# Peeling the first trips of the engine loops and dropping waits for zero or less

A Trainium2 kernel in raw Bass, reviewed for correctness before it was run.

## The reference

~~~python
import numpy as np
import jax
import jax.numpy as jnp
def _softmax(x, axis=-1):
    return jax.nn.softmax(x, axis=axis)
def _gelu(x):
    return jax.nn.gelu(x, approximate=True)
def _silu(x):
    return jax.nn.silu(x)
def _sigmoid(x):
    return jax.nn.sigmoid(x)
def _layernorm(x, axis=-1, eps=1e-05):
    m = jnp.mean(x, axis=axis, keepdims=True)
    v = jnp.var(x, axis=axis, keepdims=True)
    return (x - m) / jnp.sqrt(v + eps)
def _scatter_add(tgt, idx, src, axis=0):
    return tgt.at[idx].add(src)
def _segment_sum(src, seg, n):
    return jax.ops.segment_sum(src, seg, n)
kernel_name = 'mk_metaformer_d1_conv_nchw256_r4_f57372'
def setup_inputs(seed: int=0):
    np.random.seed(seed)
    _w = jnp.asarray
    def _rec_inputs():
        import jax
        import jax.numpy as jnp
        _gk = jax.random.key(seed)
        x = -7.109e-05 + 0.9999 * jax.random.normal(jax.random.fold_in(_gk, 1), (16, 64, 32, 32), jnp.float32)
        return x
    x = _rec_inputs()
    def _L0_conv_setup():
        import jax, jax.numpy as jnp
        import numpy as np
        B, C, H, W_ = (16, 64, 32, 32)
        key = jax.random.key(seed)
        k1, k2 = jax.random.split(key)
        x = jax.random.normal(k1, (B, C, H, W_), dtype=jnp.float32)
        Wm = jax.random.normal(k2, (C, C), dtype=jnp.float32) * (1.0 / np.sqrt(C))
        b = jnp.zeros((C,), dtype=jnp.float32)
        return {'x': x, 'W': Wm, 'b': b}
    _L0_conv_all = _L0_conv_setup()
    _L0_conv_in = {k: v for k, v in _L0_conv_all.items() if k in ('W', 'b')}
    del _L0_conv_all
    def _L0_ffn_setup():
        import math
        import jax, jax.numpy as jnp
        import numpy as np
        CAPACITY_FACTOR = 1.25
        key = jax.random.key(seed)
        ks = jax.random.split(key, 5)
        B, L, D, F, E = (8, 2048, 64, 256, 8)
        h = jax.random.normal(ks[0], (B, L, D), dtype=jnp.float32)
        gate_w = jax.random.normal(ks[1], (D, E), dtype=jnp.float32) * 0.02
        gate_b = jnp.zeros((E,), dtype=jnp.float32)
        w1 = jax.random.normal(ks[2], (E, D, F), dtype=jnp.float32) * (1.0 / math.sqrt(D))
        b1 = jnp.zeros((E, F), dtype=jnp.float32)
        w2 = jax.random.normal(ks[3], (E, F, D), dtype=jnp.float32) * (1.0 / math.sqrt(F))
        b2 = jnp.zeros((E, D), dtype=jnp.float32)
        return {'h': h, 'gate_w': gate_w, 'gate_b': gate_b, 'w1': w1, 'b1': b1, 'w2': w2, 'b2': b2}
    _L0_ffn_all = _L0_ffn_setup()
    _L0_ffn_in = {k: v for k, v in _L0_ffn_all.items() if k in ('gate_w', 'gate_b', 'w1', 'b1', 'w2', 'b2')}
    del _L0_ffn_all
    return {'x': x, 'L0_conv_W': _L0_conv_in['W'], 'L0_conv_b': _L0_conv_in['b'], 'L0_ffn_gate_w': _L0_ffn_in['gate_w'], 'L0_ffn_gate_b': _L0_ffn_in['gate_b'], 'L0_ffn_w1': _L0_ffn_in['w1'], 'L0_ffn_b1': _L0_ffn_in['b1'], 'L0_ffn_w2': _L0_ffn_in['w2'], 'L0_ffn_b2': _L0_ffn_in['b2']}
def reference(x, L0_conv_W, L0_conv_b, L0_ffn_gate_w, L0_ffn_gate_b, L0_ffn_w1, L0_ffn_b1, L0_ffn_w2, L0_ffn_b2):
    import jax
    import jax.numpy as jnp
    def _L0_conv_ref(x, W, b):
        import jax, jax.numpy as jnp
        import numpy as np
        B, C, H, W_ = (16, 64, 32, 32)
        cf = jnp.fft.fft2(x, axes=(-2, -1)).real.mean(axis=(-2, -1))
        cf = jax.nn.sigmoid(cf @ W.T + b)
        x_cft = x * cf[:, :, None, None]
        sf = jnp.fft.fft2(x.mean(axis=1, keepdims=True), axes=(-2, -1)).real.mean(axis=1)
        x_sft = x * sf[:, None, :, :]
        return x_cft + x_sft
    def _L0_ffn_ref(h, gate_w, gate_b, w1, b1, w2, b2):
        import math
        import jax, jax.numpy as jnp
        import numpy as np
        CAPACITY_FACTOR = 1.25
        B, L, D = h.shape
        E = gate_w.shape[1]
        T = B * L
        C = max(1, math.ceil(CAPACITY_FACTOR * T / E))
        x = h.reshape(T, D)
        logits = x @ gate_w + gate_b
        probs = jax.nn.softmax(logits, axis=-1)
        idx = jnp.argmax(probs, axis=-1)
        prb = jnp.take_along_axis(probs, idx[:, None], axis=1)[:, 0]
        one_hot = jax.nn.one_hot(idx, E, dtype=jnp.float32)
        pos = (jnp.cumsum(one_hot, axis=0) * one_hot).sum(-1).astype(jnp.int32) - 1
        kept = pos < C
        pos_safe = jnp.where(kept, pos, C)
        buf = jnp.zeros((E, C, D), dtype=h.dtype).at[idx, pos_safe].set(x, mode='drop')
        hmid = jax.nn.relu(jnp.einsum('ecd,edf->ecf', buf, w1) + b1[:, None, :])
        ybuf = jnp.einsum('ecf,efd->ecd', hmid, w2) + b2[:, None, :]
        pos_g = jnp.minimum(pos, C - 1)
        y_tok = ybuf[idx, pos_g] * (prb * kept)[:, None]
        y = y_tok.reshape(B, L, D)
        y = jnp.nan_to_num(y, nan=0.0, posinf=10000.0, neginf=-10000.0)
        return y
    def _gn(v, G=32, eps=1e-05):
        B_, C_, H_, W_ = v.shape
        g = v.reshape(B_, G, C_ // G, H_, W_)
        m = jnp.mean(g, axis=(2, 3, 4), keepdims=True)
        s = jnp.var(g, axis=(2, 3, 4), keepdims=True)
        return ((g - m) / jnp.sqrt(s + eps)).reshape(v.shape)
    def _ln_c(v, eps=1e-06):
        m = jnp.mean(v, axis=1, keepdims=True)
        s = jnp.var(v, axis=1, keepdims=True)
        return (v - m) / jnp.sqrt(s + eps)
    def _ln_t(v, eps=1e-05):
        m = jnp.mean(v, axis=-1, keepdims=True)
        s = jnp.var(v, axis=-1, keepdims=True)
        return (v - m) / jnp.sqrt(s + eps)
    def _to_tokens(v):
        B_, C_, H_, W_ = v.shape
        return v.reshape(B_, C_, H_ * W_).transpose(0, 2, 1)
    def _from_tokens(t, like):
        B_, C_, H_, W_ = like.shape
        return t.transpose(0, 2, 1).reshape(B_, C_, H_, W_)
    x = x + _L0_conv_ref(_ln_c(x), L0_conv_W, L0_conv_b)
    t = _to_tokens(x)
    t = t + _L0_ffn_ref(_ln_t(t), L0_ffn_gate_w, L0_ffn_gate_b, L0_ffn_w1, L0_ffn_b1, L0_ffn_w2, L0_ffn_b2)
    x = _from_tokens(t, x)
    return x
_drawn_inputs = setup_inputs
def setup_inputs(seed=0):
    import zlib
    import numpy as np
    out = dict(_drawn_inputs(seed))
    spreads = {'L0_conv_b': (0.0, 0.529),
     'L0_ffn_gate_b': (0.0, 0.1),
     'L0_ffn_b1': (0.0, 0.8),
     'L0_ffn_b2': (0.0, 0.8)}
    factors = {}
    for name, (base, spread) in spreads.items():
        noise = np.random.default_rng([zlib.crc32(name.encode()), seed]).standard_normal(out[name].shape)
        drawn = base * np.exp(spread * noise) if base else spread * noise
        out[name] = jnp.asarray(drawn.astype(out[name].dtype))
    for name, factor in factors.items():
        out[name] = (out[name] * factor).astype(out[name].dtype)
    return out
~~~

## The kernel before

This version passed the check below.

~~~python
import concourse.bass as bass
from concourse import mybir
from contextlib import ExitStack
NB, C, HW = 16, 64, 1024
P = 128
NG = NB // 2
TT = HW // P
S = 2 * TT
E, F = 8, 256
NTOK = NB * HW
CAP = -(-NTOK * 5 // (4 * E))
SLOTS = E * CAP
ROW = C + 2
ST = CAP // P
UT = 4
NU = ST // UT
YB = 5
SIDE = 32
RSQRT_SEED = float(0x5F3759DF)
class Group:
    def __init__(self, loop, offset):
        self.g = 2 * loop + offset
        self.u = offset % 2
        self.half = loop + offset // 2
def build(nc, x, conv_w, conv_b, gate_w, gate_b, w1, b1, w2, b2, const, dft, out):
    fp32, bf16, u32, i32 = mybir.dt.float32, mybir.dt.bfloat16, mybir.dt.uint32, mybir.dt.int32
    ALU, ACT, AX = mybir.AluOpType, mybir.ActivationFunctionType, mybir.AxisListType
    slot_rows = nc.dram_tensor("slot_rows", (SLOTS, ROW), fp32, kind="Internal").ap()
    token_out = nc.dram_tensor("token_out", (NTOK, C), fp32, kind="Internal").ap()
    x_rows = x.rearrange("b c h w -> (b c) (h w)")
    out_rows = out.rearrange("b c h w -> (b c) (h w)")
    with ExitStack() as ctx:
        def sb(name, shape, dt=fp32):
            return ctx.enter_context(nc.sbuf_tensor(name, shape, dt))
        def ps(name, shape):
            return ctx.enter_context(nc.psum_tensor(name, shape, fp32))
        def sem(name):
            return ctx.enter_context(nc.semaphore(name))
        kc = sb("kc", [P, const.shape[1]])
        at = 0
        views = []
        for width in (P, P, P, P, 2 * P, 4, P, P, S):
            views.append(kc[:, at:at + width])
            at += width
        ident, centre, before, ones, dft_rows, own_q, scan_keep, e_less_8, token_of = views
        dft_cols = sb("dft_cols", [S, 8, C])
        ones_row = ones[0:1, :]
        gw = sb("gw", [P, 2 * E])
        cgw = sb("cgw", [P, 2 * E])
        gb8 = sb("gb8", [P, E])
        gb = sb("gb", [P, 2, E, TT])
        cw = sb("cw", [C, C])
        cwT = sb("cwT", [C, C])
        cb = sb("cb", [1, P])
        b1r = sb("b1r", [2 * E, P])
        b1T = sb("b1T", [P, E, 2])
        b2b = sb("b2b", [P, E, C])
        w1s = [sb(f"w1s{i}", [P, F]) for i in range(2)]
        b1s = [sb(f"b1s{i}", [P, 2]) for i in range(2)]
        w2s = [sb(f"w2s{i}", [P, 2, C]) for i in range(2)]
        empty_row = sb("empty_row", [P, ST, ROW])
        zero_row = sb("zero_row", [P, S, C])
        x_in = [sb(f"x_in{i}", [P, HW]) for i in range(2)]
        sq1 = sb("sq1", [P, S, C])
        xn = sb("xn", [P, S, C])
        mix = sb("mix", [P, S, C])
        x1 = sb("x1", [P, S, C])
        x1_all = sb("x1_all", [P, NG, HW])
        x1T = sb("x1T", [P, HW])
        sq2 = sb("sq2", [P, S, C])
        vv = [sb(f"vv{i}", [P, S]) for i in range(2)]
        rstd = [sb(f"rstd{i}", [P, S]) for i in range(2)]
        nq = [sb(f"nq{i}", [P, S]) for i in range(2)]
        mean_n = sb("mean_n", [P, S])
        col = sb("col", [C, 2])
        colb = sb("colb", [C, 2, P])
        row_freq = sb("row_freq", [S, 2 * P, 4])
        cf_exp = sb("cf_exp", [P, P])
        cf_den = sb("cf_den", [P, P])
        cf = sb("cf", [P, P])
        sf_all = sb("sf_all", [P, 2, 4, TT])
        sf = sb("sf", [P, S])
        lg = sb("lg", [P, 2, E, TT])
        lgb = sb("lgb", [P, 2, E, TT])
        top = sb("top", [P, S])
        below = sb("below", [P, 2, E, TT])
        cand = sb("cand", [P, 2, E, TT])
        expo = sb("expo", [P, 2, E, TT])
        den = sb("den", [P, S])
        pick = sb("pick", [P, S])
        hot = sb("hot", [P, 2, E, TT])
        run = sb("run", [P, 2, E, TT])
        carry = sb("carry", [P, E])
        start = sb("start", [P, 2, E])
        place = sb("place", [P, 2, E, TT])
        own = sb("own", [P, 2, E, TT])
        rank = sb("rank", [P, S])
        slot_f = sb("slot_f", [P, S])
        over = sb("over", [P, S])
        token_f = sb("token_f", [P, S])
        rows = [sb(f"rows{i}", [P, S, ROW]) for i in range(2)]
        slots = [sb(f"slots{i}", [P, S], u32) for i in range(2)]
        slot_in = [sb(f"slot_in{i}", [P, ST, ROW]) for i in range(2)]
        packed = [sb(f"packed{i}", [P, ST, C]) for i in range(2)]
        xT = [sb(f"xT{i}", [P, 2 * P]) for i in range(2)]
        hid = [sb(f"hid{i}", [P, 2, 2, 2 * P]) for i in range(2)]
        y0 = sb("y0", [P, UT, C])
        bad = sb("bad", [P, UT, C])
        neg = sb("neg", [P, UT, C])
        pos = sb("pos", [P, UT, C])
        edge = sb("edge", [P, UT, C])
        wait_here = sb("wait_here", [P, 1])
        pool_zero = sb("pool_zero", [P, 1])
        pool_tick = sb("pool_tick", [P, 1])
        ys = [sb(f"ys{i}", [P, UT, C]) for i in range(YB)]
        y_in = [sb(f"y_in{i}", [P, 2, TT, C]) for i in range(2)]
        total = [sb(f"total{i}", [P, S, C]) for i in range(2)]
        o_sb = [sb(f"o_sb{i}", [P, HW]) for i in range(2)]
        psX = ps("psX", [P, HW])
        psC = ps("psC", [P, HW])
        psD = ps("psD", [P, HW])
        psT = ps("psT", [P, 512])
        psM = ps("psM", [P, 512])
        p_freq = psM[0:S, 0:2 * P]
        p_cf = psM[:, 0:P]
        p_col = psM[0:C, 256:258]
        p_sf = psM[:, 258:258 + C]
        p_base = psM[:, 322:322 + 2 * E]
        p_sum = psM[:, 338:338 + E]
        p_log = psM[:, 384:384 + P]
        const_in = sem("const_in")
        gw_zero = sem("gw_zero")
        zero_set = sem("zero_set")
        pool_ticked = sem("pool_ticked")
        weights_in = sem("weights_in")
        setup_mm = sem("setup_mm")
        setup_done = sem("setup_done")
        empty_set = sem("empty_set")
        slot_init = sem("slot_init")
        token_init = sem("token_init")
        x_loaded = [sem(f"x_loaded{i}") for i in range(2)]
        x_centred = sem("x_centred")
        x_turned = sem("x_turned")
        squared1 = sem("squared1")
        squared2 = sem("squared2")
        xn_done = sem("xn_done")
        mean_done = sem("mean_done")
        col_mm = sem("col_mm")
        col_done = sem("col_done")
        freq_mm = sem("freq_mm")
        freq_done = sem("freq_done")
        cf_mm = sem("cf_mm")
        cf_exp_done = sem("cf_exp_done")
        sf_mm = sem("sf_mm")
        sf_read = sem("sf_read")
        x1_done = sem("x1_done")
        x1_kept = sem("x1_kept")
        x1_turned = sem("x1_turned")
        x1T_done = sem("x1T_done")
        x1_centred = sem("x1_centred")
        logits_mm = sem("logits_mm")
        logits_read = sem("logits_read")
        below_done = sem("below_done")
        exp_done = sem("exp_done")
        numbered = sem("numbered")
        run_done = sem("run_done")
        base_mm = sem("base_mm")
        base_read = sem("base_read")
        rows_done = sem("rows_done")
        slots_done = sem("slots_done")
        rows_out = [sem(f"rows_out{i}") for i in range(2)]
        dve_step = sem("dve_step")
        slot_loaded = [sem(f"slot_loaded{i}") for i in range(2)]
        w_loaded = [sem(f"w_loaded{i}") for i in range(2)]
        packed_done = sem("packed_done")
        b1_set = sem("b1_set")
        slots_turned = sem("slots_turned")
        xT_done = sem("xT_done")
        hid_mm = sem("hid_mm")
        hid_done = sem("hid_done")
        y_mm = sem("y_mm")
        y_read = sem("y_read")
        y_done = sem("y_done")
        y_out = [sem(f"y_out{i}") for i in range(YB)]
        y_loaded = [sem(f"y_loaded{i}") for i in range(2)]
        total_done = sem("total_done")
        out_turned = sem("out_turned")
        out_copied = sem("out_copied")
        stored = [sem(f"stored{i}") for i in range(2)]
        N_CONST = 2 * 16
        N_WEIGHTS = 8 * 16
        N_SETUP = 3
        A_STEPS = 43
        DVE_SETUP = 6
        DVE_A_END = DVE_SETUP + NG * A_STEPS
        def each_group(engine, body):
            with engine.Fori(0, NG // 2) as k:
                for o in range(2):
                    body(Group(k, o))
        block = ctx.enter_context(nc.Block())
        @block.sync
        def _(sp):
            sp.dma_start(kc[:], const).then_inc(const_in, 16)
            sp.dma_start(dft_cols[:], dft.rearrange("k (a n) -> k a n", a=8)).then_inc(const_in, 16)
            for g in range(2):
                sp.dma_start(x_in[g][:], x_rows[g * P:(g + 1) * P, :]).then_inc(x_loaded[g], 16)
            sp.dma_start(gb8[:], gate_b.partition_broadcast(P)).then_inc(weights_in, 16)
            sp.dma_start(cw[:], conv_w).then_inc(weights_in, 16)
            for h in range(2):
                sp.dma_start(cb[0:1, h * C:(h + 1) * C],
                             conv_b.rearrange("(a n) -> a n", a=1)).then_inc(weights_in, 16)
            sp.dma_start(b1r[:], b1.rearrange("e (a f) -> (e a) f", a=2)).then_inc(weights_in, 16)
            sp.dma_start(b2b[:], b2.partition_broadcast(P)).then_inc(weights_in, 16)
            sp.wait_ge(gw_zero, 1)
            for h in range(2):
                sp.dma_start(gw[h * C:(h + 1) * C, h * E:(h + 1) * E], gate_w).then_inc(weights_in, 16)
            sp.wait_ge(empty_set, 2)
            for e in range(E):
                sp.dma_start(slot_rows[e * CAP:(e + 1) * CAP, :].rearrange("(p j) c -> p j c", p=P),
                             empty_row[:]).then_inc(slot_init, 16)
            for g in range(NG):
                sp.dma_start(token_out[g * S * P:(g + 1) * S * P, :].rearrange("(p j) c -> p j c", p=P),
                             zero_row[:]).then_inc(token_init, 16)
            with sp.Fori(0, NG // 2 - 1) as k:
                for u in range(2):
                    sp.wait_ge(x_turned, 2 * k + u + 1)
                    sp.dma_start(x_in[u][:], x_rows[bass.ds((2 * k + u + 2) * P, P), :]).then_inc(x_loaded[u], 16)
            def load_expert(k, u):
                e = 2 * k + u
                sp.dma_start(slot_in[u][:], slot_rows[bass.ds(e * CAP, CAP), :]
                             .rearrange("(p j) c -> p j c", p=P)).then_inc(slot_loaded[u], 16)
                w1e = w1[bass.ds(e, 1), :, :].rearrange("a d f -> (a d) f")
                for h in range(2):
                    sp.dma_start(w1s[u][h * C:(h + 1) * C, :], w1e).then_inc(w_loaded[u], 16)
                sp.dma_start(w2s[u][:], w2[bass.ds(e, 1), :, :]
                             .rearrange("a (h f) c -> (a f) h c", h=2)).then_inc(w_loaded[u], 16)
            for u in range(2):
                sp.wait_ge(rows_out[u], NG // 2 * S * 16)
            for u in range(2):
                load_expert(0, u)
            with sp.Fori(0, E // 2 - 1) as k:
                for u in range(2):
                    sp.wait_ge(y_mm, (2 * k + u + 1) * NU)
                    for b in range(YB):
                        sp.wait_ge(y_out[b], (2 * k + u + 1) * UT * 16)
                    load_expert(k + 1, u)
            def load_y(g, u):
                sp.dma_start(y_in[u][:], token_out[bass.ds(g * S * P, S * P), :]
                             .rearrange("(h p t) c -> p h t c", h=2, p=P)).then_inc(y_loaded[u], 16)
            for b in range(YB):
                sp.wait_ge(y_out[b], E * UT * 16)
            for u in range(2):
                load_y(u, u)
            with sp.Fori(0, NG // 2 - 1) as k:
                for u in range(2):
                    sp.wait_ge(total_done, 2 * k + u + 1)
                    load_y(2 * k + u + 2, u)
            for u in range(2):
                sp.wait_ge(stored[u], NG // 2 * 16)
        @block.gpsimd
        def _(pool):
            pool.wait_ge(zero_set, 1)
            pool.wait_ge(slot_init, E * 16)
            def tick():
                nc.gpsimd.tensor_tensor(pool_tick[:], pool_zero[:], pool_zero[:], ALU.add).then_inc(pool_ticked, 1)
            def dispatch(G):
                pool.wait_ge(pool_ticked, G.g)
                pool.wait_ge(slots_done, G.g + 1)
                pool.wait_ge(rows_done, G.g + 1)
                pool.wait_ge(numbered, G.g + 1)
                tick()
                for s in range(S):
                    pool.indirect_dma_start(
                        out=slot_rows, out_offset=bass.IndirectOffsetOnAxis(ap=slots[G.u][:, s:s + 1], axis=0),
                        in_=rows[G.u][:, s, :], in_offset=None,
                        bounds_check=SLOTS - 1, oob_is_err=False).then_inc(rows_out[G.u], 16)
            each_group(pool, dispatch)
            pool.wait_ge(token_init, NG * 16)
            with pool.Fori(0, E // 2) as k:
                for local in range(2 * NU):
                    u, j = local // NU, local % NU
                    pool.wait_ge(pool_ticked, 2 * NU * k + local + NG)
                    pool.wait_ge(y_done, 2 * NU * k + local + 1)
                    tick()
                    ids = slot_in[u][:].bitcast(u32)
                    for i in range(UT):
                        n = UT * j + i
                        pool.indirect_dma_start(
                            out=token_out, out_offset=bass.IndirectOffsetOnAxis(ap=ids[:, n, C + 1:C + 2], axis=0),
                            in_=ys[local % YB][:, i, :], in_offset=None,
                            bounds_check=NTOK - 1, oob_is_err=False).then_inc(y_out[local % YB], 16)
        @block.scalar
        def _(act):
            act.wait_ge(setup_mm, N_SETUP)
            nc.scalar.copy(cgw[:], psM[:, 0:2 * E]).then_inc(setup_done, 1)
            nc.scalar.copy(cwT[:], psM[0:C, 64:64 + C]).then_inc(setup_done, 1)
            nc.scalar.copy(b1T[:].rearrange("p e a -> p (e a)"), psM[:, 128:128 + 2 * E]).then_inc(setup_done, 1)
            def front(G):
                g = G.g
                act.wait_ge(x_centred, g + 1)
                nc.scalar.activation(sq1[:].rearrange("p s c -> p (s c)"), psC[:], ACT.Square).then_inc(squared1, 1)
                act.wait_ge(col_mm, g + 1)
                nc.scalar.copy(colb[:], p_col.unsqueeze(2).to_broadcast([C, 2, P])).then_inc(col_done, 1)
                act.wait_ge(freq_mm, g + 1)
                nc.scalar.copy(row_freq[:], p_freq.unsqueeze(2).to_broadcast([S, 2 * P, 4])).then_inc(freq_done, 1)
                act.wait_ge(cf_mm, g + 1)
                nc.scalar.activation(cf_exp[:], p_cf, ACT.Exp, scale=-1.0).then_inc(cf_exp_done, 1)
            def back(G):
                g, u = G.g, G.u
                for half in range(2):
                    act.wait_ge(x1_turned, 2 * g + half + 1)
                    nc.scalar.copy(x1T[:, 512 * half:512 * (half + 1)], psT[:]).then_inc(x1T_done, 1)
                nc.scalar.copy(x1_all[:, bass.ds(g, 1), :].rearrange("p a n -> p (a n)"),
                               x1[:].rearrange("p s c -> p (s c)")).then_inc(x1_kept, 1)
                act.wait_ge(x1_centred, g + 1)
                nc.scalar.activation(sq2[:].rearrange("p s c -> p (s c)"), psD[:], ACT.Square).then_inc(squared2, 1)
                act.wait_ge(below_done, g + 1)
                nc.scalar.activation(expo[:], below[:], ACT.Exp).then_inc(exp_done, 1)
            def a_group(G):
                front(G)
                back(G)
            each_group(act, a_group)
            def unit(k, local):
                n, e, w = 2 * NU * k + local, 2 * k + local // NU, local % 2
                act.wait_ge(hid_mm, n + 1)
                act.wait_ge(b1_set, e + 1)
                for half in range(2):
                    hidden = (psX, psC)[w][:].rearrange("p (a f n) -> p a f n", a=2, f=2)[:, :, half, :]
                    nc.scalar.activation(hid[w][:, half, :, :], hidden, ACT.Relu, bias=b1s[local // NU][:, half:half + 1]).then_inc(hid_done, 1)
            def turn(k, local):
                n, e, u, w = 2 * NU * k + local, 2 * k + local // NU, local // NU, local % 2
                if local % NU == 0:
                    act.wait_ge(slot_loaded[u], 16 * (k + 1))
                    if not isinstance(k, int) or k:
                        act.wait_ge(slots_turned, (e - 1) * NU)
                    nc.scalar.copy(packed[u][:], slot_in[u][:, :, 0:C]).then_inc(packed_done, 1)
                    nc.scalar.copy(b1s[u][:], b1T[:, bass.ds(e, 1), :].rearrange("p a b -> p (a b)")).then_inc(b1_set, 1)
                act.wait_ge(slots_turned, n + 1)
                nc.scalar.copy(xT[w][:], psT[:, 256 * w:256 * (w + 1)]).then_inc(xT_done, 1)
            turn(0, 0)
            turn(0, 1)
            def pair(k, last):
                for local in range(2 * NU):
                    unit(k, local)
                    if not last or local + 2 < 2 * NU:
                        turn(k + (local + 2) // (2 * NU), (local + 2) % (2 * NU))
            with act.Fori(0, E // 2 - 1) as k:
                pair(k, False)
            pair(E // 2 - 1, True)
            def c_group(G):
                act.wait_ge(out_turned, G.g + 1)
                nc.scalar.copy(o_sb[G.u][:].rearrange("q (p t) -> q t p", t=TT),
                               (psX, psC)[G.u][:].rearrange("q (t p) -> q t p", t=TT)).then_inc(out_copied, 1)
                act.wait_ge(out_copied, G.g + 1)
                act.dma_start(out_rows[bass.ds(G.g * P, P), :], o_sb[G.u][:]).then_inc(stored[G.u], 16)
            for g in range(2):
                c_group(Group(0, g))
            with act.Fori(1, NG // 2) as k:
                for o in range(2):
                    act.wait_ge(stored[o], k * 16)
                    c_group(Group(k, o))
        @block.vector
        def _(dve):
            nc.vector.memset(gw[:], 0.0).then_inc(gw_zero, 1)
            nc.vector.memset(zero_row[:], 0.0).then_inc(empty_set, 1)
            nc.vector.memset(empty_row[:], 1.0).then_inc(empty_set, 1)
            nc.vector.memset(pool_zero[:], 0.0).then_inc(zero_set, 1)
            nc.vector.memset(carry[:], 0.0).then_inc(dve_step, 1)
            dve.wait_ge(weights_in, N_WEIGHTS)
            nc.vector.tensor_copy(gb[:], gb8[:].unsqueeze(1).unsqueeze(3).to_broadcast([P, 2, E, TT])).then_inc(dve_step, 1)
            dve.wait_ge(const_in, N_CONST)
            nc.vector.tensor_copy(token_f[:], token_of).then_inc(dve_step, 1)
            dve.wait_ge(dve_step, 3)
            class Steps:
                def __init__(self, base):
                    self.base, self.n = base, 0
                def done(self, instruction):
                    instruction.then_inc(dve_step, 1)
                    self.n += 1
                    return self.n
                def wait(self, n):
                    dve.wait_ge(dve_step, self.base + n)
            def inverse_root(st, i, sums, eps):
                v, y, q = vv[i], rstd[i], nq[i]
                st.wait(sums)
                st.wait(st.done(nc.vector.tensor_scalar(v[:], v[:], 1.0 / C, eps, ALU.mult, ALU.add)))
                st.wait(st.done(nc.vector.tensor_scalar(y[:].bitcast(i32), v[:].bitcast(i32), -0.5, RSQRT_SEED,
                                                        ALU.mult, ALU.add)))
                for _ in range(3):
                    st.wait(st.done(nc.vector.tensor_tensor(q[:], y[:], y[:], ALU.mult)))
                    st.wait(st.done(nc.vector.scalar_tensor_tensor(q[:], q[:], -0.5, v[:], ALU.mult, ALU.mult)))
                    st.wait(st.done(nc.vector.scalar_tensor_tensor(y[:], q[:], 1.5, y[:], ALU.add, ALU.mult)))
            def over_c(tile):
                return tile[:].unsqueeze(2).to_broadcast([P, S, C])
            def thc(tile):
                return tile.rearrange("p (t h) c -> p t h c", h=2)
            def ht_e(tile):
                return tile[:].rearrange("p h e t -> p h t e")
            def th(tile):
                return tile[:].rearrange("p (t h) -> p h t", h=2)
            def over_e(tile):
                return th(tile).unsqueeze(2).to_broadcast([P, 2, E, TT])
            def front(G, st):
                g = G.g
                dve.wait_ge(squared1, g + 1)
                v = st.done(nc.vector.tensor_reduce(vv[0][:], sq1[:], AX.X, ALU.add))
                inverse_root(st, 0, v, 1e-6)
                nc.vector.tensor_tensor(xn[:], psC[:].rearrange("p (s c) -> p s c", c=C), over_c(rstd[0]),
                                        ALU.mult).then_inc(xn_done, 1)
                dve.wait_ge(xn_done, g + 1)
                nc.vector.tensor_reduce(mean_n[:], xn[:], AX.X, ALU.add).then_inc(mean_done, 1)
                dve.wait_ge(cf_exp_done, g + 1)
                st.wait(st.done(nc.vector.tensor_scalar(cf_den[:], cf_exp[:], 1.0, None, ALU.add)))
                st.wait(st.done(nc.vector.reciprocal(cf[:], cf_den[:])))
                dve.wait_ge(sf_mm, g + 1)
                nc.vector.tensor_tensor(
                    sf_all[:], p_sf.rearrange("p (h q t) -> p h q t", h=2, q=4),
                    own_q.unsqueeze(1).unsqueeze(3).to_broadcast([P, 2, 4, TT]), ALU.mult).then_inc(sf_read, 1)
                dve.wait_ge(sf_read, g + 1)
                st.wait(st.done(nc.vector.tensor_reduce(th(sf), sf_all[:].rearrange("p h q t -> p h t q"),
                                                        AX.X, ALU.add)))
                st.wait(st.done(nc.vector.tensor_tensor(
                    thc(mix[:]), cf[:].rearrange("p (h c) -> p h c", h=2).unsqueeze(1).to_broadcast([P, TT, 2, C]),
                    thc(over_c(sf)), ALU.add)))
                st.wait(st.done(nc.vector.tensor_tensor(mix[:], mix[:], xn[:], ALU.mult)))
                dve.wait_ge(x_turned, g + 1)
                dve.wait_ge(x1_kept, g)
                dve.wait_ge(x1_turned, 2 * g)
                nc.vector.tensor_tensor(x1[:], mix[:], psX[:].rearrange("p (s c) -> p s c", c=C),
                                        ALU.add).then_inc(x1_done, 1)
            def back(G, st):
                g, u = G.g, G.u
                dve.wait_ge(squared2, g + 1)
                v = st.done(nc.vector.tensor_reduce(vv[1][:], sq2[:], AX.X, ALU.add))
                inverse_root(st, 1, v, 1e-5)
                dve.wait_ge(rows_out[u], G.half * S * 16)
                nc.vector.tensor_tensor(rows[u][:, :, 0:C], psD[:].rearrange("p (s c) -> p s c", c=C),
                                        over_c(rstd[1]), ALU.mult).then_inc(rows_done, 1)
                nc.vector.tensor_copy(rows[u][:].bitcast(u32)[:, :, C + 1], token_f[:]).then_inc(numbered, 1)
                dve.wait_ge(numbered, g + 1)
                numbers = st.done(nc.vector.tensor_scalar(token_f[:], token_f[:], float(S * P), None, ALU.add))
                dve.wait_ge(logits_mm, g + 1)
                nc.vector.tensor_tensor(
                    lg[:].rearrange("p h e t -> p t h e"), p_log.rearrange("p (t h e) -> p t h e", t=TT, h=2),
                    rstd[1][:].rearrange("p (t h) -> p t h", h=2).unsqueeze(3).to_broadcast([P, TT, 2, E]),
                    ALU.mult).then_inc(logits_read, 1)
                dve.wait_ge(logits_read, g + 1)
                st.wait(st.done(nc.vector.tensor_tensor(lgb[:], lg[:], gb[:], ALU.add)))
                st.wait(st.done(nc.vector.tensor_reduce(th(top), ht_e(lgb), AX.X, ALU.max)))
                nc.vector.tensor_tensor(below[:], lgb[:], over_e(top), ALU.subtract).then_inc(below_done, 1)
                dve.wait_ge(below_done, g + 1)
                st.wait(st.done(nc.vector.scalar_tensor_tensor(
                    cand[:].rearrange("p h e t -> p (h e t)"), below[:].rearrange("p h e t -> p (h e t)"), 0.0,
                    e_less_8, ALU.is_equal, ALU.mult)))
                st.wait(st.done(nc.vector.tensor_reduce(th(pick), ht_e(cand), AX.X, ALU.min)))
                hot_n = st.done(nc.vector.tensor_tensor(hot[:], cand[:], over_e(pick), ALU.is_equal))
                st.wait(hot_n)
                nc.vector.tensor_tensor_scan(run[:].rearrange("p h e t -> p (h e t)"), scan_keep,
                                             hot[:].rearrange("p h e t -> p (h e t)"), 0.0,
                                             ALU.mult, ALU.add).then_inc(run_done, 1)
                dve.wait_ge(exp_done, g + 1)
                st.wait(st.done(nc.vector.tensor_reduce(th(den), ht_e(expo), AX.X, ALU.add)))
                prob = st.done(nc.vector.reciprocal(rows[u][:, :, C], den[:]))
                dve.wait_ge(base_mm, g + 1)
                st.wait(st.done(nc.vector.tensor_tensor(
                    start[:], p_base.rearrange("p (h e) -> p h e", h=2),
                    carry[:].unsqueeze(1).to_broadcast([P, 2, E]), ALU.add)))
                nc.vector.tensor_tensor(carry[:], carry[:], p_sum, ALU.add).then_inc(base_read, 1)
                st.wait(st.done(nc.vector.tensor_tensor(
                    place[:], run[:], start[:].unsqueeze(3).to_broadcast([P, 2, E, TT]), ALU.add)))
                st.wait(st.done(nc.vector.tensor_tensor(own[:], place[:], hot[:], ALU.mult)))
                st.wait(st.done(nc.vector.tensor_reduce(th(rank), ht_e(own), AX.X, ALU.add)))
                st.done(nc.vector.scalar_tensor_tensor(slot_f[:], pick[:], float(CAP), rank[:], ALU.mult, ALU.add))
                st.wait(st.done(nc.vector.tensor_scalar(over[:], rank[:], float(CAP), float(1 << 20),
                                                        ALU.is_gt, ALU.mult)))
                st.wait(prob)
                st.wait(numbers)
                nc.vector.scalar_tensor_tensor(slots[u][:], slot_f[:], float(E * CAP - 1), over[:], ALU.add,
                                               ALU.add).then_inc(slots_done, 1)
                dve.wait_ge(slots_done, g + 1)
                dve.wait_ge(base_read, g + 1)
            def a_group(G):
                st = Steps(3 + A_STEPS * G.g)
                front(G, st)
                back(G, st)
                assert st.n == A_STEPS, st.n
            each_group(dve, a_group)
            def unit(k, local):
                n, e, u, j, w, b = 2 * NU * k + local, 2 * k + local // NU, local // NU, local % NU, local % 2, local % YB
                y = ys[b]
                st = Steps(3 + A_STEPS * NG + Y_STEPS * n)
                dve.wait_ge(y_mm, n + 1)
                nc.vector.tensor_tensor(y0[:], psD[:, 512 * w:512 * w + UT * C].rearrange("p (i c) -> p i c", c=C),
                                        b2b[:, bass.ds(e, 1), :].to_broadcast([P, UT, C]),
                                        ALU.add).then_inc(y_read, 1)
                dve.wait_ge(y_read, n + 1)
                dve.wait_ge(y_out[b], (2 * k + u) * UT * 16)
                st.wait(st.done(nc.vector.tensor_tensor(
                    y[:], y0[:], slot_in[u][:, UT * j:UT * (j + 1), C:C + 1].to_broadcast([P, UT, C]), ALU.mult)))
                st.done(nc.vector.tensor_scalar(bad[:], y[:], 0.0, 0.0, ALU.mult, ALU.not_equal))
                st.done(nc.vector.tensor_scalar(neg[:], y[:], 0.0, -1e4, ALU.is_lt, ALU.mult))
                st.wait(st.done(nc.vector.tensor_scalar(pos[:], y[:], 0.0, 1e4, ALU.is_gt, ALU.mult)))
                edges = st.done(nc.vector.tensor_tensor(edge[:], neg[:], pos[:], ALU.add))
                st.wait(edges)
                nc.vector.memset(wait_here[:], 0.0)
                flat = "p i c -> p (i c)"
                nc.vector.copy_predicated(y[:].rearrange(flat), bad[:].bitcast(u32).rearrange(flat),
                                          edge[:].rearrange(flat)).then_inc(y_done, 1)
                dve.wait_ge(y_done, n + 1)
            Y_STEPS = 5
            with dve.Fori(0, E // 2) as k:
                for local in range(2 * NU):
                    unit(k, local)
            def c_group(G):
                dve.wait_ge(y_loaded[G.u], 16 * (G.half + 1))
                dve.wait_ge(out_turned, G.g - 1)
                nc.vector.tensor_tensor(
                    total[G.u][:].rearrange("p (t h) c -> p h t c", h=2),
                    x1_all[:, bass.ds(G.g, 1), :].rearrange("p a (t h c) -> p (a h) t c", t=TT, h=2),
                    y_in[G.u][:], ALU.add).then_inc(total_done, 1)
            for g in range(2):
                dve.wait_ge(y_loaded[g], 16)
                nc.vector.tensor_tensor(
                    total[g][:].rearrange("p (t h) c -> p h t c", h=2),
                    x1_all[:, g, :].rearrange("p (t h c) -> p h t c", t=TT, h=2),
                    y_in[g][:], ALU.add).then_inc(total_done, 1)
            with dve.Fori(1, NG // 2) as k:
                for o in range(2):
                    c_group(Group(k, o))
        @block.tensor
        def _(pe):
            pe.wait_ge(const_in, N_CONST)
            pe.wait_ge(weights_in, N_WEIGHTS)
            nc.tensor.matmul(psM[:, 0:2 * E], centre, gw[:], start=True, stop=True).then_inc(setup_mm, 1)
            nc.tensor.transpose(psM[0:C, 64:64 + C], cw[:], ident[0:C, 0:C]).then_inc(setup_mm, 1)
            nc.tensor.transpose(psM[:, 128:128 + 2 * E], b1r[:], ident[0:2 * E, 0:2 * E]).then_inc(setup_mm, 1)
            pe.wait_ge(setup_done, N_SETUP)
            def front(G):
                g, u = G.g, G.u
                xv = x_in[u][:].rearrange("q (p t) -> q t p", t=TT)
                pe.wait_ge(x_loaded[u], 16 * (G.half + 1))
                pe.wait_ge(xn_done, g)
                for t in range(TT):
                    last = nc.tensor.matmul(psC[:, t * P:(t + 1) * P], xv[:, t, :], centre, start=True, stop=True)
                last.then_inc(x_centred, 1)
                pe.wait_ge(x1_done, g)
                for t in range(TT):
                    last = nc.tensor.transpose(psX[:, t * P:(t + 1) * P], xv[:, t, :], ident)
                last.then_inc(x_turned, 1)
                pe.wait_ge(xn_done, g + 1)
                pe.wait_ge(base_read, g)
                for h in range(2):
                    last = nc.tensor.matmul(p_col[:, h:h + 1], xn[0:1, h, :], ones[0:1, 0:1], start=True, stop=True)
                last.then_inc(col_mm, 1)
                pe.wait_ge(mean_done, g + 1)
                pe.wait_ge(col_done, g + 1)
                nc.tensor.matmul(p_freq, mean_n[:], dft_rows, start=True, stop=True).then_inc(freq_mm, 1)
                pe.wait_ge(freq_done, g + 1)
                for h in range(2):
                    o = p_cf[:, h * C:(h + 1) * C]
                    nc.tensor.matmul(o, colb[:, h, :], cwT[:], start=True, stop=False)
                    last = nc.tensor.matmul(o, ones_row, cb[0:1, h * C:(h + 1) * C], start=False, stop=True)
                last.then_inc(cf_mm, 1)
                pe.wait_ge(cf_exp_done, g + 1)
                for a in range(8):
                    last = nc.tensor.matmul(p_sf, row_freq[:, a * 32:(a + 1) * 32, :].rearrange("k r q -> k (r q)"),
                                            dft_cols[:, a, :], start=(a == 0), stop=(a == 7))
                last.then_inc(sf_mm, 1)
            def back(G):
                g = G.g
                pe.wait_ge(x1_done, g + 1)
                for half in range(2):
                    pe.wait_ge(x1T_done, 2 * g + half)
                    for i in range(TT // 2):
                        t = half * TT // 2 + i
                        last = nc.tensor.transpose(psT[:, i * P:(i + 1) * P],
                                                   x1[:, 2 * t:2 * t + 2, :].rearrange("p s c -> p (s c)"), ident)
                    last.then_inc(x1_turned, 1)
                pe.wait_ge(x1T_done, 2 * g + 2)
                pe.wait_ge(rows_done, g)
                for t in range(TT):
                    last = nc.tensor.matmul(psD[:, t * P:(t + 1) * P], x1T[:, t * P:(t + 1) * P], centre,
                                            start=True, stop=True)
                last.then_inc(x1_centred, 1)
                pe.wait_ge(sf_read, g + 1)
                for t in range(TT):
                    last = nc.tensor.matmul(p_log[:, t * 2 * E:(t + 1) * 2 * E], x1T[:, t * P:(t + 1) * P], cgw[:],
                                            start=True, stop=True)
                last.then_inc(logits_mm, 1)
                pe.wait_ge(run_done, g + 1)
                pe.wait_ge(logits_read, g + 1)
                counts = run[:].rearrange("p h e t -> p (h e) t")[:, :, TT - 1]
                nc.tensor.matmul(p_base[:, 0:E], before, counts[:, 0:E], start=True, stop=True)
                nc.tensor.matmul(p_base[:, E:], before, counts[:, E:], start=True, stop=False)
                nc.tensor.matmul(p_base[:, E:], ones, counts[:, 0:E], start=False, stop=True)
                nc.tensor.matmul(p_sum, ones, counts[:, 0:E], start=True, stop=False)
                nc.tensor.matmul(p_sum, ones, counts[:, E:], start=False, stop=True).then_inc(base_mm, 1)
            def a_group(G):
                front(G)
                back(G)
            each_group(pe, a_group)
            def turn(k, local):
                n, u, j, w = 2 * NU * k + local, local // NU, local % NU, local % 2
                if j == 0:
                    pe.wait_ge(packed_done, 2 * k + u + 1)
                if not (isinstance(k, int) and k == 0 and local == 0):
                    pe.wait_ge(xT_done, n)
                for i in range(2):
                    s = UT * j + 2 * i
                    last = nc.tensor.transpose(
                        psT[:, 256 * w + P * i:256 * w + P * (i + 1)], packed[u][:, s:s + 2, :].rearrange("p s c -> p (s c)"), ident)
                last.then_inc(slots_turned, 1)
            def up(k, local):
                n, u, j, w = 2 * NU * k + local, local // NU, local % NU, local % 2
                if j == 0:
                    pe.wait_ge(w_loaded[u], 48 * (k + 1))
                pe.wait_ge(xT_done, n + 1)
                for half in range(2):
                    for a in range(2):
                        last = nc.tensor.matmul(
                            (psX, psC)[w][:, 512 * a + 256 * half:512 * a + 256 * (half + 1)],
                            w1s[u][C * a:C * (a + 1), P * half:P * (half + 1)], xT[w][C * a:C * (a + 1), :],
                            start=True, stop=True)
                last.then_inc(hid_mm, 1)
            def down(k, local):
                n, u, j, w = 2 * NU * k + local, local // NU, local % NU, local % 2
                pe.wait_ge(hid_done, 2 * n + 2)
                if not (isinstance(k, int) and k == 0 and local < 2):
                    pe.wait_ge(y_read, n - 1)
                for i in range(2):
                    for a in range(2):
                        o = psD[:, 512 * w + C * (2 * i + a):512 * w + C * (2 * i + a + 1)]
                        for half in range(2):
                            last = nc.tensor.matmul(o, hid[w][:, half, a, P * i:P * (i + 1)], w2s[u][:, half, :],
                                                    start=(half == 0), stop=(half == 1))
                last.then_inc(y_mm, 1)
            def pair(k, last):
                def there(local):
                    return (k + local // (2 * NU), local % (2 * NU))
                for local in range(2 * NU):
                    if not last or local + 1 < 2 * NU:
                        up(*there(local + 1))
                    if not last or local + 2 < 2 * NU:
                        turn(*there(local + 2))
                    down(k, local)
            turn(0, 0)
            turn(0, 1)
            up(0, 0)
            pair(0, False)
            with pe.Fori(1, E // 2 - 1) as k:
                pair(k, False)
            pair(E // 2 - 1, True)
            def c_group(G):
                pe.wait_ge(total_done, G.g + 1)
                for t in range(TT):
                    last = nc.tensor.transpose((psX, psC)[G.u][:, t * P:(t + 1) * P],
                                               total[G.u][:, 2 * t:2 * t + 2, :].rearrange("p s c -> p (s c)"), ident)
                last.then_inc(out_turned, 1)
            for g in range(2):
                c_group(Group(0, g))
            with pe.Fori(1, NG // 2) as k:
                for o in range(2):
                    pe.wait_ge(out_copied, 2 * k + o - 1)
                    c_group(Group(k, o))
_INS = ["x", "L0_conv_W", "L0_conv_b", "L0_ffn_gate_w", "L0_ffn_gate_b", "L0_ffn_w1", "L0_ffn_b1", "L0_ffn_w2",
        "L0_ffn_b2"]
def constants():
    import numpy as np
    p = np.arange(P)
    ident = np.eye(P)
    same_half = (p[:, None] // C == p[None, :] // C)
    centre = ident - same_half / C
    before = (p[:, None] < p[None, :]).astype(float)
    ones = np.ones((P, P))
    i, q = p // 4, p % 4
    turns = 2 * np.pi / SIDE
    u = np.arange(SIDE)
    rows = np.zeros((P, 2, 4, SIDE))
    for r in range(4):
        angle = turns * np.outer(i, u)
        rows[:, 0, r, :] = np.where(q[:, None] == r, np.cos(angle), 0) / C
        rows[:, 1, r, :] = np.where(q[:, None] == r, np.sin(angle), 0) / C
    own_q = (q[:, None] == np.arange(4)[None, :]).astype(float)
    keep = np.broadcast_to(np.arange(TT) != 0, (2 * E, TT)).reshape(1, -1).repeat(P, 0).astype(float)
    e_less_8 = np.broadcast_to((np.arange(E) - E)[None, :, None], (2, E, TT)).reshape(1, -1).repeat(P, 0)
    t, h = np.arange(S) // 2, np.arange(S) % 2
    token = TT * p[:, None] + t[None, :] + HW * h[None, :]
    const = np.concatenate([ident, centre, before, ones, rows.reshape(P, -1), own_q, keep, e_less_8, token], 1)
    cols = np.zeros((S, 2, 4, 2, SIDE))
    for s in range(S):
        for r in range(4):
            angle = turns * (8 * r + t[s]) * u
            cols[s, 0, r, h[s], :] = np.cos(angle)
            cols[s, 1, r, h[s], :] = -np.sin(angle)
    return const.astype(np.float32), cols.reshape(S, -1).astype(np.float32)
def kernel(**inputs):
    import numpy as _np
    import concourse.bacc as _bacc
    from concourse import mybir as _mybir
    from concourse.bass_utils import run_bass_kernel_spmd as _run
    nc = _bacc.Bacc("TRN2", target_bir_lowering=False, num_devices=1)
    arrays, args = {}, []
    const, dft = constants()
    for name, a in [(n, inputs[n]) for n in _INS] + [("const", const), ("dft", dft)]:
        a = _np.ascontiguousarray(a)
        arrays[f"in_{name}_dram"] = a
        args.append(nc.dram_tensor(f"in_{name}_dram", a.shape, _mybir.dt.from_np(a.dtype), kind="ExternalInput").ap())
    args.append(nc.dram_tensor("out_dram", (NB, C, 32, 32), _mybir.dt.float32, kind="ExternalOutput").ap())
    build(nc, *args)
    r = _run(nc, [arrays], core_ids=[0])
    return r.results[0]["out_dram"]
~~~

## The change

The change unrolls the first two groups of the group loop on every compute engine, and the first expert pair on ScalarE and VectorE. These trips then have plain integer indices. A helper, `wait_past`, emits a wait only when its value is a register expression or a positive integer, so the first trips no longer carry waits that hold from the start. The same helper replaces the hand-written `isinstance` conditions in the `turn` and `down` functions.

~~~diff
--- before.py
+++ after.py
@@ -192,10 +192,15 @@
         N_SETUP = 3
         A_STEPS = 43
         DVE_SETUP = 6
         DVE_A_END = DVE_SETUP + NG * A_STEPS
+        def wait_past(engine, semaphore, value):
+            if not isinstance(value, int) or value > 0:
+                engine.wait_ge(semaphore, value)
         def each_group(engine, body):
-            with engine.Fori(0, NG // 2) as k:
+            for g in range(2):
+                body(Group(0, g))
+            with engine.Fori(1, NG // 2) as k:
                 for o in range(2):
                     body(Group(k, o))
         block = ctx.enter_context(nc.Block())
         @block.sync
@@ -263,9 +268,9 @@
             pool.wait_ge(slot_init, E * 16)
             def tick():
                 nc.gpsimd.tensor_tensor(pool_tick[:], pool_zero[:], pool_zero[:], ALU.add).then_inc(pool_ticked, 1)
             def dispatch(G):
-                pool.wait_ge(pool_ticked, G.g)
+                wait_past(pool, pool_ticked, G.g)
                 pool.wait_ge(slots_done, G.g + 1)
                 pool.wait_ge(rows_done, G.g + 1)
                 pool.wait_ge(numbered, G.g + 1)
                 tick()
@@ -330,10 +335,9 @@
             def turn(k, local):
                 n, e, u, w = 2 * NU * k + local, 2 * k + local // NU, local // NU, local % 2
                 if local % NU == 0:
                     act.wait_ge(slot_loaded[u], 16 * (k + 1))
-                    if not isinstance(k, int) or k:
-                        act.wait_ge(slots_turned, (e - 1) * NU)
+                    wait_past(act, slots_turned, (e - 1) * NU)
                     nc.scalar.copy(packed[u][:], slot_in[u][:, :, 0:C]).then_inc(packed_done, 1)
                     nc.scalar.copy(b1s[u][:], b1T[:, bass.ds(e, 1), :].rearrange("p a b -> p (a b)")).then_inc(b1_set, 1)
                 act.wait_ge(slots_turned, n + 1)
                 nc.scalar.copy(xT[w][:], psT[:, 256 * w:256 * (w + 1)]).then_inc(xT_done, 1)
@@ -343,9 +347,10 @@
                 for local in range(2 * NU):
                     unit(k, local)
                     if not last or local + 2 < 2 * NU:
                         turn(k + (local + 2) // (2 * NU), (local + 2) % (2 * NU))
-            with act.Fori(0, E // 2 - 1) as k:
+            pair(0, False)
+            with act.Fori(1, E // 2 - 1) as k:
                 pair(k, False)
             pair(E // 2 - 1, True)
             def c_group(G):
                 act.wait_ge(out_turned, G.g + 1)
@@ -423,18 +428,18 @@
                     thc(mix[:]), cf[:].rearrange("p (h c) -> p h c", h=2).unsqueeze(1).to_broadcast([P, TT, 2, C]),
                     thc(over_c(sf)), ALU.add)))
                 st.wait(st.done(nc.vector.tensor_tensor(mix[:], mix[:], xn[:], ALU.mult)))
                 dve.wait_ge(x_turned, g + 1)
-                dve.wait_ge(x1_kept, g)
-                dve.wait_ge(x1_turned, 2 * g)
+                wait_past(dve, x1_kept, g)
+                wait_past(dve, x1_turned, 2 * g)
                 nc.vector.tensor_tensor(x1[:], mix[:], psX[:].rearrange("p (s c) -> p s c", c=C),
                                         ALU.add).then_inc(x1_done, 1)
             def back(G, st):
                 g, u = G.g, G.u
                 dve.wait_ge(squared2, g + 1)
                 v = st.done(nc.vector.tensor_reduce(vv[1][:], sq2[:], AX.X, ALU.add))
                 inverse_root(st, 1, v, 1e-5)
-                dve.wait_ge(rows_out[u], G.half * S * 16)
+                wait_past(dve, rows_out[u], G.half * S * 16)
                 nc.vector.tensor_tensor(rows[u][:, :, 0:C], psD[:].rearrange("p (s c) -> p s c", c=C),
                                         over_c(rstd[1]), ALU.mult).then_inc(rows_done, 1)
                 nc.vector.tensor_copy(rows[u][:].bitcast(u32)[:, :, C + 1], token_f[:]).then_inc(numbered, 1)
                 dve.wait_ge(numbered, g + 1)
@@ -493,9 +498,9 @@
                 nc.vector.tensor_tensor(y0[:], psD[:, 512 * w:512 * w + UT * C].rearrange("p (i c) -> p i c", c=C),
                                         b2b[:, bass.ds(e, 1), :].to_broadcast([P, UT, C]),
                                         ALU.add).then_inc(y_read, 1)
                 dve.wait_ge(y_read, n + 1)
-                dve.wait_ge(y_out[b], (2 * k + u) * UT * 16)
+                wait_past(dve, y_out[b], (2 * k + u) * UT * 16)
                 st.wait(st.done(nc.vector.tensor_tensor(
                     y[:], y0[:], slot_in[u][:, UT * j:UT * (j + 1), C:C + 1].to_broadcast([P, UT, C]), ALU.mult)))
                 st.done(nc.vector.tensor_scalar(bad[:], y[:], 0.0, 0.0, ALU.mult, ALU.not_equal))
                 st.done(nc.vector.tensor_scalar(neg[:], y[:], 0.0, -1e4, ALU.is_lt, ALU.mult))
@@ -507,14 +512,16 @@
                 nc.vector.copy_predicated(y[:].rearrange(flat), bad[:].bitcast(u32).rearrange(flat),
                                           edge[:].rearrange(flat)).then_inc(y_done, 1)
                 dve.wait_ge(y_done, n + 1)
             Y_STEPS = 5
-            with dve.Fori(0, E // 2) as k:
+            for local in range(2 * NU):
+                unit(0, local)
+            with dve.Fori(1, E // 2) as k:
                 for local in range(2 * NU):
                     unit(k, local)
             def c_group(G):
                 dve.wait_ge(y_loaded[G.u], 16 * (G.half + 1))
-                dve.wait_ge(out_turned, G.g - 1)
+                wait_past(dve, out_turned, G.g - 1)
                 nc.vector.tensor_tensor(
                     total[G.u][:].rearrange("p (t h) c -> p h t c", h=2),
                     x1_all[:, bass.ds(G.g, 1), :].rearrange("p a (t h c) -> p (a h) t c", t=TT, h=2),
                     y_in[G.u][:], ALU.add).then_inc(total_done, 1)
@@ -538,18 +545,18 @@
             def front(G):
                 g, u = G.g, G.u
                 xv = x_in[u][:].rearrange("q (p t) -> q t p", t=TT)
                 pe.wait_ge(x_loaded[u], 16 * (G.half + 1))
-                pe.wait_ge(xn_done, g)
+                wait_past(pe, xn_done, g)
                 for t in range(TT):
                     last = nc.tensor.matmul(psC[:, t * P:(t + 1) * P], xv[:, t, :], centre, start=True, stop=True)
                 last.then_inc(x_centred, 1)
-                pe.wait_ge(x1_done, g)
+                wait_past(pe, x1_done, g)
                 for t in range(TT):
                     last = nc.tensor.transpose(psX[:, t * P:(t + 1) * P], xv[:, t, :], ident)
                 last.then_inc(x_turned, 1)
                 pe.wait_ge(xn_done, g + 1)
-                pe.wait_ge(base_read, g)
+                wait_past(pe, base_read, g)
                 for h in range(2):
                     last = nc.tensor.matmul(p_col[:, h:h + 1], xn[0:1, h, :], ones[0:1, 0:1], start=True, stop=True)
                 last.then_inc(col_mm, 1)
                 pe.wait_ge(mean_done, g + 1)
@@ -569,16 +576,16 @@
             def back(G):
                 g = G.g
                 pe.wait_ge(x1_done, g + 1)
                 for half in range(2):
-                    pe.wait_ge(x1T_done, 2 * g + half)
+                    wait_past(pe, x1T_done, 2 * g + half)
                     for i in range(TT // 2):
                         t = half * TT // 2 + i
                         last = nc.tensor.transpose(psT[:, i * P:(i + 1) * P],
                                                    x1[:, 2 * t:2 * t + 2, :].rearrange("p s c -> p (s c)"), ident)
                     last.then_inc(x1_turned, 1)
                 pe.wait_ge(x1T_done, 2 * g + 2)
-                pe.wait_ge(rows_done, g)
+                wait_past(pe, rows_done, g)
                 for t in range(TT):
                     last = nc.tensor.matmul(psD[:, t * P:(t + 1) * P], x1T[:, t * P:(t + 1) * P], centre,
                                             start=True, stop=True)
                 last.then_inc(x1_centred, 1)
@@ -602,10 +609,9 @@
             def turn(k, local):
                 n, u, j, w = 2 * NU * k + local, local // NU, local % NU, local % 2
                 if j == 0:
                     pe.wait_ge(packed_done, 2 * k + u + 1)
-                if not (isinstance(k, int) and k == 0 and local == 0):
-                    pe.wait_ge(xT_done, n)
+                wait_past(pe, xT_done, n)
                 for i in range(2):
                     s = UT * j + 2 * i
                     last = nc.tensor.transpose(
                         psT[:, 256 * w + P * i:256 * w + P * (i + 1)], packed[u][:, s:s + 2, :].rearrange("p s c -> p (s c)"), ident)
@@ -624,10 +630,9 @@
                 last.then_inc(hid_mm, 1)
             def down(k, local):
                 n, u, j, w = 2 * NU * k + local, local // NU, local % NU, local % 2
                 pe.wait_ge(hid_done, 2 * n + 2)
-                if not (isinstance(k, int) and k == 0 and local < 2):
-                    pe.wait_ge(y_read, n - 1)
+                wait_past(pe, y_read, n - 1)
                 for i in range(2):
                     for a in range(2):
                         o = psD[:, 512 * w + C * (2 * i + a):512 * w + C * (2 * i + a + 1)]
                         for half in range(2):
~~~

## The check

The check is the build for the chip, then a run in the instruction-level simulator with its race detector on. The run must end, and the outputs must be finite and agree with the reference within bounds. The ways it can end:

A. it passes
B. a data race: two accesses to the same memory (SBUF, PSUM or DRAM) that nothing orders, a PSUM bank conflict among them
C. a semaphore race: a wait that different increments can meet, or an increment or clear that is not ordered with a wait and can change what the wait sees
D. deadlock or hang: instructions wait on each other for ever, whether the build finds the cycle, the simulator stops, or the run times out
E. NaN or inf turns up in an output or on the way
F. wrong values: finite, but they differ from the reference by more than the check allows
G. a read of memory that was never written or still holds another tile's data, or an access out of bounds
H. the build refuses the kernel: no space, an operand or instruction that the hardware rules do not allow, or a check of the builder such as low-precision accumulation
I. the chip stops the program with an error

## The review, before the run

**Trip coverage.** With 16 images, `NG` = 8. `each_group` now runs `Group(0, 0)` and `Group(0, 1)`, then `Fori(1, 4)` with two offsets, so g = 0..7 once each and in order. `u` = 0, 1 and `half` = 0 match the old first trip. `CAP` = 2560, so `ST` = 20, `NU` = 5 and one expert pair has 10 units. ScalarE runs `pair(0, False)`, `Fori(1, 3)` and `pair(3, True)`, hence k = 0..3. VectorE runs `unit(0, local)` and then `Fori(1, 4)`, also k = 0..3. PE already had this form. Increment totals are unchanged.

**Every dropped wait.** The helper drops only integers of zero or less, and a semaphore that starts at zero meets those at once.
- `pool_ticked, G.g`: dropped at g = 0. At g = 1 the wait for 1 stays and orders the second write of `pool_tick`.
- `x1_kept, g` and `x1_turned, 2 * g`: dropped at g = 0, when `x1` has no earlier reader. At g = 1 they are 1 and 2.
- `rows_out[u], G.half * S * 16`: zero for both peeled groups, which are the first uses of `rows[0]` and `rows[1]`. At loop k = 1 it is 256, which is 16 DMAs of 16.
- `y_out[b], (2 * k + u) * UT * 16`: zero for locals 0..4, the first use of each of the five `ys`. Locals 5..9 still wait for 64.
- `xn_done`, `x1_done`, `base_read` and `rows_done` on PE: dropped only at g = 0, kept as 1 at g = 1.
- `x1T_done, 2 * g + half`: dropped at (0, 0). At (0, 1) the wait for 1 stays, so `psT` is not overwritten before ScalarE has copied the first half.
- `slots_turned, (e - 1) * NU`: dropped for e = 0 and 1, the first fills of `packed[0]` and `packed[1]`. `turn(1, 0)`, called from the peeled pair, has e = 2 and waits for 5.
- `xT_done, n` and `y_read, n - 1` on PE: the same cases are skipped as under the old conditions (n = 0, and n = 0 or 1).
- `out_turned, G.g - 1`: used only inside `Fori(1, ...)`, so always emitted.

**Same-engine ordering.** The Trainium skill's VectorE page says that a read after a write on one engine needs a semaphore. No dropped wait served as one. The `st.wait` chain, `numbered`, `below_done`, `slots_done` and `y_done` all remain. `Steps(3 + A_STEPS * G.g)` gives bases 3 and 46 for the peeled groups, following the three setup increments.

**PSUM banks.** The sharing of `psM`, `psT`, `psX`, `psC` and `psD` is unchanged. `psM` setup results are still guarded by `pe.wait_ge(setup_done, N_SETUP)`. The hand-over to the expert phase goes through `slot_loaded`, `packed_done` and `xT_done`, as before.

**Deadlock.** Each engine issues the same instructions in the same order. Removing waits adds no cycle.

**Integer indices.** `bass.ds(g, 1)` and `bass.ds(e, 1)` now receive integers for `x1_all` and `b2b`. The earlier version already used this form in `turn(0, 0)` on `b1T`, followed by a rearrange that needs the size-one axis. The `to_broadcast([P, UT, C])` on `b2b` therefore still sees an axis of one. `Y_STEPS = 5` is assigned before the first peeled `unit` call.

**Loop values.** In this kernel's `Fori` loops, k is not an integer (the replaced `not isinstance(k, int)` tests relied on that), so `wait_past` always emits there.

**Numerics and initialisation.** No arithmetic, shape or dtype changed. `carry`, `token_f`, `empty_row` and `zero_row` are set as before.

**Least trusted place.** Immediate-valued waits now precede VectorE and Pool instructions that previously saw register-valued ones, such as `tensor_tensor_scan` and the `tick()` ahead of the indirect DMAs. `wait_here` and `tick` still stand before `copy_predicated` and the indirect DMAs, so the structure that passed is intact.

Chances: A 90%, B 3%, C 2%, D 1%, E 0.5%, F 1%, G 0.5%, H 1.5%, I 0.5%.

Forecast: A

## The result

The version passed the check.

## Which parts matter

Each of these was run through the same check:

- the change without its part at lines 334 to 428 (from `if not isinstance(k, int) or k:`) of the kernel before: passed the check
- the change without its part at lines 546 to 573 (from `pe.wait_ge(x1_done, g)`) of the kernel before: passed the check

## Why

The trip counts balance. `NG // 2` is 4, so `each_group` runs `body(Group(0, g))` for two groups and then `engine.Fori(1, NG // 2)` with two offsets. That is g = 0 to 7, once each and in order. ScalarE's expert work is `pair(0, False)`, `act.Fori(1, E // 2 - 1)` and `pair(E // 2 - 1, True)`, which is k = 0 to 3. VectorE runs `unit(0, local)` and then `dve.Fori(1, E // 2)`, also k = 0 to 3. Leaving a loop start at 0 beside the peeled copy would have repeated work and broken the totals of that loop (not run).

The helper drops a wait only under `if not isinstance(value, int) or value > 0:`. A semaphore starts at zero, so each dropped wait was already met and ordered nothing. The values that sit next to zero are the ones that matter:

- **`psT` in `back`.** `wait_past(pe, x1T_done, 2 * g + half)` gives 0 for the first half of group 0 and 1 for the second half. The wait for 1 stays and keeps PE from overwriting `psT` before ScalarE has copied the first half. A test of `value > 1` would have removed it and left a race on `psT` (not run).
- **`ys`.** `wait_past(dve, y_out[b], (2 * k + u) * UT * 16)` is 0 for locals 0 to 4, the first use of each of the five buffers. For locals 5 to 9 it is 64, which is the four scatters of 16 that the first use issues.
- **`rows`.** `wait_past(dve, rows_out[u], G.half * S * 16)` is 0 for both peeled groups, the first uses of `rows[0]` and `rows[1]`. At loop index 1 it is 256, all sixteen scatters of the earlier group.
- **`packed`.** `(e - 1) * NU` is -5 and 0 for e = 0 and 1, the first fills. The peeled `pair(0, False)` calls `turn(1, 0)`, where e = 2 and the wait is for 5. That equals the five turns that read `packed[0]`.
- **`psD` in `down`.** `wait_past(pe, y_read, n - 1)` is -1 and 0 for n = 0 and 1, the two cases that the old condition skipped. Each is the first use of its half of `psD` in the expert phase.

VectorE's step bases also hold. `Steps(3 + A_STEPS * G.g)` gives 3 and 46 for the peeled groups. `Y_STEPS = 5` stands above the first peeled `unit` call. Moving the calls above that line would have failed in Python when `unit` read the name (not run).

Two runs with parts left out also passed. One restored the old condition in ScalarE's `turn`, its expert loop from 0, and the plain `x1_kept` and `x1_turned` waits. The other restored the plain `x1_done`, `base_read` and `x1T_done` waits on PE. A ScalarE expert loop from 0 therefore works beside VectorE's peeled one. Plain waits whose value is the integer 0 are accepted at those places. Neither part is needed for the pass.

The version before the change passed too, so peeling was not required for correctness. No run shows what a wait for a negative integer would do, and none tests the remaining helper calls one by one. No timing is shown.

## On a chip

Nothing shown ran on a chip, so speed and the effect of the longer instruction streams stay open. The Trainium skill's PSUM page says that two engines on one bank and quadrant at the same time raise an error and can corrupt data; in this code the same semaphores keep the engines apart as before, but only the simulator has tested that.

## The review in hindsight

The forecast was right. The deciding step was the list under "Every dropped wait", which put numbers into each call at the peeled trips and paired several of the zeros, such as those of `rows_out`, `y_out` and `slots_turned`, with a first use. It also noted the nearest kept value, such as "At (0, 1) the wait for 1 stays" for `psT` and "has e = 2 and waits for 5" for `packed`. Together with the trip ranges and the paragraph on integer indices, that covers what the change touches.

The place it named as least trusted, immediate-valued waits where register-valued ones stood before, gave no trouble. The code already used immediate waits widely, for example in `turn(0, 0)` and in PE's `pair(0, False)`, so that worry could have been narrowed from the text, though those examples are on ScalarE and PE and not at `tensor_tensor_scan` or the scatters. There is no real flaw in the reasoning.

## What to carry to other kernels

When first trips are peeled and a helper drops waits by value, put the integer into every call at every peeled trip. Each dropped wait should fall on the first use of its buffer (for PSUM, of its bank), with any use in an earlier phase ordered by another wait, and the first positive value should equal the count that the semaphore reaches when the earlier users of that buffer are done. Then check that the peeled trips plus the shortened loop run each index once, and that any per-trip base or constant is defined before the first peeled call.
